# A change to a kernel

A Trainium2 kernel in raw Bass. Each change is traced through the code before it is run; then its result is given, and at the end why.

## The inputs

From the reference program:

~~~python
kernel_name = 'mk_seq_postln_d1_jaxref_r4_b46bf4'
~~~

The reference program's inputs, by name, type and shape:

~~~text
L0_attn_x: float32 [2, 2048, 256]
L0_attn_w_qkv: float32 [768, 256]
L0_attn_w_o: float32 [256, 256]
L0_attn_ln1_g: float32 [256]
L0_attn_ln1_b: float32 [256]
L0_attn_ln2_g: float32 [256]
L0_attn_ln2_b: float32 [256]
L0_attn_mlp_w1: float32 [1024, 256]
L0_attn_mlp_b1: float32 [1024]
L0_attn_mlp_w2: float32 [256, 1024]
L0_attn_mlp_b2: float32 [256]
L0_ffn_wqkv: float32 [2, 256, 1536]
L0_ffn_q_scale: float32 [2, 64]
L0_ffn_k_scale: float32 [2, 64]
L0_ffn_wo: float32 [2, 512, 256]
L0_ffn_ln_g: float32 [2, 256]
L0_ffn_ln_b: float32 [2, 256]
L0_ffn_w1: float32 [2, 256, 1364]
L0_ffn_b1: float32 [2, 1364]
L0_ffn_w2: float32 [2, 682, 256]
L0_ffn_b2: float32 [2, 256]
~~~

## The kernel

This version passes the check below. Parts that the changes do not touch are left out, as marked.

~~~python
from contextlib import ExitStack
import concourse.bass as bass
import numpy as np
from concourse import mybir
F32 = mybir.dt.float32
F32R = mybir.dt.float32r
ALU = mybir.AluOpType
ACT = mybir.ActivationFunctionType
AX = mybir.AxisListType
P = 128
B, SEQ, D = 2, 2048, 256
TOK = B * SEQ
NCH = TOK // P
U = 4
ITERS = NCH // U
KD = D // P
GT = 4 * P
NGRP = TOK // GT
LAYERS = 2
# ... lines 20 to 25 left out
        self.NH, self.DH = heads, dim
# ... lines 27 to 34 left out
        self.WCOLS = KD * self.QKV + self.KO * D
# ... lines 36 to 40 left out
ATT_A = Attention(heads=16, dim=16, rows=48, row_step=64, ahead=1)
ATT_B = Attention(heads=8, dim=64, rows=64, row_step=64, ahead=2)
class Mlp:
    def __init__(self, hidden, tile, gated):
        self.H, self.FT, self.gated = hidden, tile, gated
# ... lines 46 to 48 left out
        self.WCOLS = KD * self.IN + self.NF * D
MLP_A = Mlp(4 * D, P, False)
MLP_B = Mlp(int(D * 4 * 2 / 3), 114, True)
WA = max(ATT_A.WCOLS, ATT_B.WCOLS)
WM = max(MLP_A.WCOLS, MLP_B.WCOLS)
def build(nc, io):
    x_state = nc.dram_tensor("x_state", ((LAYERS + 1) * TOK, D), F32, kind="Internal").ap()
# ... lines 56 to 59 left out
    with ctx:
        def sbuf(name, shape, dt=F32, at=ctx):
            return at.enter_context(nc.sbuf_tensor(name, shape, dt))
        def sem(name):
            return ctx.enter_context(nc.semaphore(name))
        bank = [ctx.enter_context(nc.psum_tensor(f"bank{i}", [P, 512], F32)) for i in range(8)]
        work = bank[0:3]
# ... lines 67 to 71 left out
        wm_hi, wm_lo = sbuf("wm_hi", [P, WM], F32R), sbuf("wm_lo", [P, WM], F32R)
        ident = sbuf("ident", [P, P])
        zero_row = sbuf("zero_row", [P, 2, P])
        minus_half = sbuf("minus_half", [P, 16])
# ... lines 76 to 81 stand in the diff
        v_tok = [sbuf(f"v_tok{i}", [P, 512], at=at_ctx) for i in range(U)]
        masked = [sbuf(f"masked{i}", [P, 512], at=at_ctx) for i in range(2)]
        probs = [sbuf(f"probs{i}", [P, 512], at=at_ctx) for i in range(2)]
        pt = [sbuf(f"pt{i}", [P, 512], at=at_ctx) for i in range(2)]
        neg_max = sbuf("neg_max", [P, 16], at=at_ctx)
        row_sum = sbuf("row_sum", [P, 2, 16], at=at_ctx)
        inv_sum = sbuf("inv_sum", [P, 16], at=at_ctx)
        o_tok = sbuf("o_tok", [P, 512], at=at_ctx)
        o_hi, o_lo = sbuf("o_hi", [P, 512], F32R, at_ctx), sbuf("o_lo", [P, 512], F32R, at_ctx)
        y_out = sbuf("y_out", [P, 2, D], at=at_ctx)
        mask = sbuf("mask", [P, 2 * P], at=at_ctx)
        mask0 = sbuf("mask0", [P, 2 * P], at=at_ctx)
        mask0_prev = sbuf("mask0_prev", [P, ITERS, P], at=at_ctx)
        b_ctx = ExitStack()
        rope_in = sbuf("rope_in", [P, U, D], at=b_ctx)
        rope = sbuf("rope", [P, 4, 64], at=b_ctx)
        rope_scale = sbuf("rope_scale", [P, 4, 64], at=b_ctx)
        qk = [sbuf("q_tok", [P, 512], at=b_ctx), sbuf("k_tok", [P, 512], at=b_ctx)]
# ... lines 100 to 111 left out
        stats = sbuf("stats", [P, 6], at=a_ctx)
        mean_var = sbuf("mean_var", [P, 2], at=a_ctx)
        var_eps = sbuf("var_eps", [P, 1], at=a_ctx)
        rstd = sbuf("rstd", [P, 1], at=a_ctx)
        q_stack = sbuf("q_stack", [P, 16, 4, 16], F32R, a_ctx)
        k_stack = sbuf("k_stack", [P, 16, 4, 16], F32R, a_ctx)
        q_t_a = sbuf("q_t_a", [P, ATT_A.NT, P], F32R, a_ctx)
        k_t_a = sbuf("k_t_a", [P, ATT_A.NT, (U + 1) * P], F32R, a_ctx)
# ... lines 120 to 138 stand in the diff
        g_sum = [sbuf(f"g_sum{i}", [P, 4, D], at=m_ctx) for i in range(2)]
        g_new = sbuf("g_new", [P, 4, D], at=m_ctx)
        g_fin = sbuf("g_fin", [P, 4, D], at=m_ctx)
        m_ctx.close()
        consts_loaded = sem("consts_loaded")
# ... lines 144 to 146 left out
        wa_loaded, wm_loaded = sem("wa_loaded"), sem("wm_loaded")
        wa_split, wm_split = sem("wa_split"), sem("wm_split")
        wa_hi_done, wm_hi_done = sem("wa_hi_done"), sem("wm_hi_done")
        def sems(prefix, names):
# ... lines 151 to 169 stand in the diff
                if not isinstance(v, int):
                    eng.lower_val(v)
# ... lines 172 to 195 left out
        def sp_attention(sp, c, S, layer):
            gated = c is ATT_B
            def load(n_local, slot):
                rows = bass.ds(n_local * P, P) if not isinstance(n_local, int) else slice(n_local * P, n_local * P + P)
                if c is ATT_A:
                    sp.dma_start(x_in[:, slot, 0:2, :].rearrange("p a d -> p (a d)"),
                                 io["x"][rows, :]).then_inc(S[f"load{slot}"], 16)
                    return
                srow = bass.ds(layer * TOK + n_local * P, P)
                hrow = bass.ds(layer * (TOK + P) + n_local * P, P)
                s = S[f"load{slot}"]
                sp.dma_start(x_in[:, slot, 0:3:2, :], x_state[srow, :].rearrange("p (a d) -> p a d", a=2)).then_inc(s, 16)
                sp.dma_start(x_in[:, slot, 1, :], x_state_sh[hrow, :]).then_inc(s, 16)
                sp.dma_start(rope_in[:, slot, :], io["rope"][rows, :]).then_inc(s, 16)
            def prologue(base):
# ... lines 211 to 219 left out
                else:
                    sp.dma_start(mask[:], io["mask_b"]).then_inc(S["params"], 16)
                    sp.dma_start(mask0[:], io["mask_b"]).then_inc(S["params"], 16)
                    sp.dma_start(mask0_prev[:], io["mask_b0"]).then_inc(S["params"], 16)
                    sp.dma_start(rope_scale[:].rearrange("p a d -> p (a d)"),
                                 io["rope_scale"][bass.ds(layer * P, P), :]).then_inc(S["params"], 16)
# ... lines 226 to 232 left out
            def step(g, e, j, g_local, more):
                sp.wait_ge(S["y_ready"], g + 1)
                rows = bass.ds(g_local * P, P) if not isinstance(g_local, int) else slice(g_local * P, g_local * P + P)
                hrows = bass.ds(g_local * P + 1, P) if not isinstance(g_local, int) else \
                    slice(g_local * P + 1, g_local * P + 1 + P)
                sp.dma_start(x_mid[rows, :], y_out[:, e % 2, :]).then_inc(S[f"store{e % 2}"], 16)
                if gated:
# ... lines 240 to 245 stand in the diff
                sp.wait_ge(S[f"store{e}"], n * (NCH // 2) + n if layer is None else
# ... lines 247 to 275 stand in the diff
                                   1 if layer is None else layer + 2)
            base = 0 if layer is None else layer * NGRP
            def store(t_local, t):
                s = S["store"]
                if c is MLP_A:
                    sp.wait_ge(S["fin_ready"], t + 1)
                    sp.dma_start(token_rows(x_state, t_local * GT), g_fin[:]).then_inc(s, 16)
                    sp.dma_start(token_rows(x_state_sh, t_local * GT + 1, slice(0, P)), g_fin[:, :, P:D]).then_inc(s, 16)
                    return
                sp.dma_start(token_rows(x_state, (layer + 1) * TOK + t_local * GT), g_new[:]).then_inc(s, 16)
                sp.dma_start(token_rows(x_state_sh, (layer + 1) * (TOK + P) + t_local * GT + 1, slice(0, P)),
                             g_new[:, :, P:D]).then_inc(s, 16)
                sp.wait_ge(S["fin_ready"], t + 1)
                sp.dma_start(token_rows(io["out"], t_local * GT), g_fin[:]).then_inc(S["out_store"], 16)
            n = 32
            with sp.Fori(0, NGRP // 2 - 1) as i:
                t0 = sp.snap(i * 2) if layer is None else sp.snap(layer * NGRP + i * 2)
# ... lines 293 to 298 stand in the diff
                store(NGRP - 2 + e, base + NGRP - 2 + e)
            sp.wait_ge(S["store"], base * n + (n * NGRP + n))
            if c is MLP_B:
                sp.wait_ge(S["out_store"], base * 16 + (16 * NGRP + 16))
            at = SEQ if c is MLP_A else (layer + 1) * (TOK + P) + SEQ
            r = slice(at, at + 1) if isinstance(at, int) else bass.ds(at, 1)
            sp.dma_start(x_state_sh[r, :], zero_row[0:1, 1, :]).then_inc(zero_rows_stored, 16)
        @block.sync
        def _(sp):
            for e in range(2):
                sp.sem_inc(SA[f"store{e}"], 16)
                sp.sem_inc(SB[f"store{e}"], 32)
            sp.sem_inc(MA["store"], 32)
            sp.sem_inc(MB["store"], 32)
# ... lines 313 to 323 stand in the diff
                sp_attention(sp, ATT_B, SB, layer)
                sp_mlp(sp, MLP_B, MB, layer)
# ... lines 326 to 330 left out
        def pe_attention(pe, c, S, layer):
# ... lines 332 to 336 left out
            def project(n, part, n_before=None):
                if part == 0:
                    pe.wait_ge(S["h_hi"], n + 1)
                    pe.wait_ge(S["h_lo"], n + 1)
                if c is ATT_A:
# ... lines 342 to 344 left out
                    done = S[["q_proj", "v_proj"][part]]
                else:
# ... lines 347 to 349 left out
                    done = S[["q_proj", "k_proj", "v_proj"][part]]
# ... lines 351 to 353 left out
                mm.then_inc(done, 1)
            def transpose_x(m, slot):
                if c is ATT_A:
                    pe.wait_ge(S["z_ready"], m + 1)
                    src = z[:, :]
                else:
                    pe.wait_ge(S[f"load{slot}"], load_count(c, m, slot))
                    src = x_in[:, slot, 0:2, :].rearrange("p a d -> p (a d)")
                for k in range(KD):
                    mm = nc.tensor.transpose(work[1][:, k * P:k * P + P], src[:, k * P:k * P + P], ident[:])
                mm.then_inc(S["xt_ready"], 1)
            def transpose_tiles(bank_, source, tile0, done):
                for i in range(4):
                    mm = nc.tensor.transpose(bank_[:, i * P:i * P + P], source[:, (tile0 + i) * P:(tile0 + i + 1) * P],
                                             ident[:])
# ... lines 369 to 376 stand in the diff
                    pe.wait_ge(S["kt_copied"], n * 2 + (part - 1))
                src = (k_stack if part < 2 else q_stack)[:].rearrange("p h s d -> p (h s d)").bitcast(F32)
                transpose_tiles(work[1 + part % 2], src, 4 * (part % 2), S["kt_ready" if part < 2 else "qt_ready"])
            def transpose_qk(n, projected):
                for i, (rotated, squared, done) in enumerate((("q_rot", "q_squared", "qt_ready"),
                                                              ("k_rot", "k_squared", "kt_ready"))):
                    if projected is not None:
                        pe.wait_ge(S[squared], projected + 1)
# ... lines 385 to 406 left out
            def value_pair(g, e, p):
                by, k, per = evacuator(c, p)
# ... lines 409 to 449 left out
            def step_a(g, e, j, g_local, more):
                for p in range(c.NP):
# ... lines 452 to 461 left out
                    if p == 0:
                        pe.wait_ge(S["v_copied"], g + 1)
# ... lines 464 to 474 left out
                        transpose_x(g + 2, (e + 2) % U)
# ... lines 476 to 481 stand in the diff
                for p in range(c.NP):
# ... lines 483 to 487 left out
                    if p == 0:
                        pe.wait_ge(S["v_copied"], g + 1)
# ... lines 490 to 497 left out
                if more[1]:
# ... lines 499 to 506 stand in the diff
        def evacuator(c, p):
# ... lines 508 to 514 stand in the diff
            w2_lo = wm_lo[:, KD * c.IN:c.WCOLS].rearrange("p (k n) -> p k n", k=c.NF)
            h_banks, xt_banks = bank[0:4], bank[4:6]
            y_banks = [bank[6:8], bank[2:4]]
            def transpose_z(t):
                pe.wait_ge(S["z_ready"], t + 1)
                for k in range(KD):
                    for i in range(4):
                        mm = nc.tensor.transpose(xt_banks[k][:, i * P:i * P + P], g_z[:, i, k * P:k * P + P], ident[:])
                mm.then_inc(S["xt_ready"], 1)
            def hidden(t, f, steady):
                r = c.rows[f]
                if c.gated:
                    if f >= 2:
                        pe.wait_ge(S["hid_ready"], t * c.NF + (f - 1))
# ... lines 529 to 542 left out
            def down(t, half):
                for f in range(c.NF):
                    r = c.rows[f]
                    if half == 0:
                        pe.wait_ge(S["u_hi"], t * c.NF + (f + 1))
                        if c.gated:
                            pe.wait_ge(S[["u_lo_dve", "u_lo_pool"][f % 2]], t * 3 + (f // 2 + 1))
# ... lines 550 to 555 left out
                mm.then_inc(S["y_ready"], 1)
            def group(t, more, steady=True):
                pe.wait_ge(S["h_hi"], t + 1)
                pe.wait_ge(S["h_lo"], t + 1)
                for f in range(c.NF):
                    hidden(t, f, steady)
                if more:
                    transpose_z(t + 1)
# ... lines 564 to 571 stand in the diff
                group(pe.snap(i + 0) if layer is None else pe.snap(layer * NGRP + i), True)
            group(base + (NGRP - 1), False)
        @block.tensor
        def _(pe):
            pe.wait_ge(consts_loaded, 16)
            pe_attention(pe, ATT_A, SA, None)
# ... lines 578 to 593 left out
        def dve_attention(v, c, S, layer):
# ... lines 595 to 599 left out
            def layer_norm_stats(m, slot):
                v.wait_ge(S[f"load{slot}"], load_count(c, m, slot))
                nc.vector.bn_stats(stats[:], x_in[:, slot, 0:2, :].rearrange("p a d -> p (a d)")).then_inc(S["ln_stats"], 1)
                wait_apart(v, (S["ln_stats"], m + 1))
                nc.vector.bn_aggr(mean_var[:], stats[:]).then_inc(S["ln_aggr"], 1)
                v.wait_ge(S["ln_aggr"], m + 1)
                nc.vector.tensor_scalar_add(var_eps[:], mean_var[:, 1:2], EPS).then_inc(S["ln_var"], 1)
            def normalize(m, slot):
                v.wait_ge(S["ln_rstd"], m + 1)
                nc.vector.tensor_scalar(z[:], x_in[:, slot, 0:2, :].rearrange("p a d -> p (a d)"), mean_var[:, 0:1], rstd[:], ALU.subtract,
                                        ALU.mult).then_inc(S["z_ready"], 1)
            def h_transposed(m):
                v.wait_ge(S["xt_ready"], m + 1)
                if c is ATT_A:
                    for k in range(KD):
                        ins = nc.vector.tensor_scalar(h32[:, k * P:k * P + P], work[1][:, k * P:k * P + P],
                                                      vec_a[:, k:k + 1], vec_a[:, 2 + k:3 + k], ALU.mult, ALU.add)
                    ins.then_inc(S["h32_ready"], 1)
                else:
                    v.wait_ge(S["h_hi"], m + 1)
# ... lines 620 to 633 stand in the diff
                                        ALU.add).then_inc(S["norm2_part"], 1)
                if i == 1:
                    v.wait_ge(S["norm2_part"], 2 * n + 2)
# ... lines 637 to 643 stand in the diff
            def scale_rotated(n):
                for i, summed, done in ((0, "q_parts", "q_rot"), (1, "k_parts", "k_rot")):
                    v.wait_ge(S[summed], 4 * n + 4)
                    v.wait_ge(S["rnorm_ready"], n + 1)
                    r = rnorm[:, 8 * i:8 * i + 8].unsqueeze(2).to_broadcast([P, c.NH, c.DH])
                    nc.vector.tensor_tensor(heads(rot[i][:]), heads(cos_part[i][:]), r, ALU.mult).then_inc(S[done], 1)
            def copy_q_t(n, half=0):
                v.wait_ge(S["qt_ready"], n * c.TB + (half + 1))
                q_t = q_t_a if c is ATT_A else q_t_b
                nc.vector.tensor_copy(q_t[:, 4 * half:4 * half + 4, :].rearrange("p t q -> p (t q)"),
                                      work[1 + half][:]).then_inc(S["qt_copied"], 1)
# ... lines 655 to 668 left out
            def copy_probs(g, p):
                by, k, per = evacuator(c, p)
# ... lines 671 to 688 left out
            def add_residual(g, e):
                v.wait_ge(S["wo_ready"], g + 1)
                per = 16 if c is ATT_A else 32
# ... lines 692 to 727 left out
            def step_a(g, e, j, g_local, more):
                before, ms = (e - 1) % U, (e + 2) % U
                for p in range(c.NP):
# ... lines 731 to 754 left out
                    if p == 6:
                        if more[1]:
# ... lines 757 to 765 stand in the diff
                for p in range(c.NP):
                    copy_probs(g, p)
# ... lines 768 to 773 left out
                    if p == 2 and more[2]:
                        norms(n, 1)
# ... lines 776 to 781 stand in the diff
                    it = layer * ITERS + (j + 2)
                normalize_heads(g, e)
                if more[1]:
                    mask_pair(g + 1, (e + 1) % U, 0, it)
                split_o(g)
                if more[1]:
# ... lines 788 to 793 stand in the diff
            x = qk[i][:].rearrange("p (h d) -> p h d", d=64)
            half = 32
            def table(a, lo, hi):
                return rope[:, a, lo:hi].unsqueeze(1).to_broadcast([P, 8, hi - lo])
            engine.tensor_tensor(cos_part[i][:].rearrange("p (h d) -> p h d", d=64), x, table(2 * i, 0, 64),
                                 ALU.mult).then_inc(done, 1)
            s = squares[i][:].rearrange("p (h d) -> p h d", d=64)
# ... lines 801 to 809 stand in the diff
                return g_in[slot][:, i, 0:2, :].rearrange("p a d -> p (a d)")
            def norm_stats(t, slot):
                v.wait_ge(S[f"load{slot}"], m_load_count(c, t, slot))
                for i in range(4):
                    ins = nc.vector.bn_stats(g_stats[:, i, :], ln_in(slot, i))
                ins.then_inc(S["stats"], 1)
                wait_apart(v, (S["stats"], t + 1))
                for i in range(4):
                    ins = nc.vector.bn_aggr(g_mv[:, i, :], g_stats[:, i, :])
                ins.then_inc(S["aggr"], 1)
                v.wait_ge(S["aggr"], t + 1)
                nc.vector.tensor_scalar_add(g_ve[:], g_mv[:, :, 1], EPS).then_inc(S["var"], 1)
            def normalize(t, slot):
                v.wait_ge(S["rstd"], t + 1)
                for i in range(4):
                    ins = nc.vector.tensor_scalar(g_z[:, i, :], ln_in(slot, i), g_mv[:, i, 0:1],
                                                  g_rstd[:, i:i + 1], ALU.subtract, ALU.mult)
                ins.then_inc(S["z_ready"], 1)
            def gain_bias(t):
                v.wait_ge(S["xt_ready"], t + 1)
                for k in range(KD):
                    nc.vector.tensor_scalar(g_h32[:, k, :], bank[4 + k][:], vec[:, g0c + k:g0c + k + 1],
                                            vec[:, g0c + 2 + k:g0c + 3 + k], ALU.mult, ALU.add).then_inc(S["h32_ready"], 1)
            def value(t, f):
# ... lines 834 to 839 left out
                nc.vector.scalar_tensor_tensor(hid[f % 2][0:r, :], bank[(2 * f + 1) % 4][0:r, :], vec[0:r, 4 + f:5 + f],
                                               gate[f % 2][0:r, :], ALU.add, ALU.mult).then_inc(S["hid_ready"], 1)
            def low(t, f):
# ... lines 843 to 845 left out
                if c.gated:
                    v.wait_ge(S["hid_ready"], t * c.NF + (f + 1))
                nc.vector.tensor_tensor(u_lo[0:r, f, :], src[f % 2][0:r, :], u_hi[0:r, f, :].bitcast(F32),
                                        ALU.subtract).then_inc(S["u_lo_dve"], 1)
            def second_product(t, slot):
                v.wait_ge(S["res_ready"], t + 1)
                if c is MLP_B:
                    v.wait_ge(S["store"], t * 32 + 32)
                for i in range(4):
                    if i % 2 == 0:
                        v.wait_ge(S["y_ready"], t * 2 + (i // 2 + 1))
                    y = bank[(6, 7, 2, 3)[i]]
# ... lines 858 to 863 stand in the diff
                for i in range(4):
                    ins = nc.vector.bn_stats(f_stats[:, i, :], g_sum[slot][:, i, :])
# ... lines 866 to 872 left out
            def finish(t, slot):
                if c is MLP_A:
                    v.wait_ge(S["store"], t * 32 + 32)
                else:
                    v.wait_ge(S["out_store"], t * 16 + 16)
# ... lines 878 to 882 left out
            def group(t, slot, more, steady=True):
                for f in range(c.NF):
# ... lines 885 to 894 left out
                    if f == 2 and more:
                        norm_stats(t + 1, 1 - slot)
                    if f == 4 and more:
                        normalize(t + 1, 1 - slot)
                if more:
# ... lines 900 to 909 stand in the diff
                for e in range(2):
                    group(t0 + e, 1 - e, True)
# ... lines 912 to 923 left out
        def split_high(a, hi, loaded, hi_done, cols, i, before):
            a.wait_ge(loaded, before * 16 + 16)
            at = piece(cols, i)
            nc.scalar.activation(hi[:, at], w_raw[:, at], ACT.Copy).then_inc(hi_done, 1)
        def act_attention(a, c, S, layer):
            k_t = k_t_a if c is ATT_A else k_t_b
            if c is ATT_A:
# ... lines 931 to 937 stand in the diff
                    a.wait_ge(S["h32_ready"], m + 1)
                    nc.scalar.activation(h_hi[:], h32[:], ACT.Copy).then_inc(S["h_hi"], 1)
                else:
                    a.wait_ge(S["xt_ready"], m + 1)
                    nc.scalar.activation(h_hi[:], work[1][:, 0:D], ACT.Copy).then_inc(S["h_hi"], 1)
            def copy_qkv(n, slot, part, steady=True):
# ... lines 944 to 954 stand in the diff
                    return
# ... lines 956 to 964 stand in the diff
                    nc.scalar.activation(v_tok[slot][:], work[0][:], ACT.Copy).then_inc(S["v_copied"], 1)
            def copy_k_t(n, slot, half=0):
                a.wait_ge(S["kt_ready"], n * c.TB + (half + 1))
                src = work[(1 + half) if c is ATT_A else 2][:].rearrange("p (t q) -> p t q", q=P)
# ... lines 969 to 971 left out
                nc.scalar.activation(k_t[:, rows, (slot + 1) * P:(slot + 2) * P], src, ACT.Copy).then_inc(S["kt_copied"], 1)
# ... lines 973 to 982 left out
            def copy_probs(g, p):
                by, k, per = evacuator(c, p)
# ... lines 985 to 1012 left out
            def step_a(g, e, j, g_local, more):
                ns = (e + 1) % U
                for p in range(c.NP):
# ... lines 1016 to 1028 left out
                        split_mlp_high(pieces_of_step(c, j, e)[p - 2])
                    if p == 6 and more[2]:
# ... lines 1031 to 1036 stand in the diff
                    copy_probs(g, p)
                    if p + 2 < c.NP:
# ... lines 1039 to 1047 left out
                    exponentials(g + 1, e + 1, 0)
                if more[3]:
# ... lines 1050 to 1057 stand in the diff
                nc.scalar.activation(g_h_hi[:], g_h32[:], ACT.Copy).then_inc(S["h_hi"], 1)
            def gates(t, f):
                r = c.rows[f]
                if c.gated:
                    a.wait_ge(S["in_ready"], t * (2 * c.NF) + (2 * f + 1))
                    if f >= 2:
                        a.wait_ge(S["hid_ready"], t * c.NF + (f - 1))
                    src = bank[(2 * f) % 4]
                else:
                    a.wait_ge(S["in_ready"], t * c.NF + (f + 1))
                    if f >= 2:
                        a.wait_ge(S["u_lo_dve"], t * c.NF + (f - 1))
                    src = bank[f % 4]
                nc.scalar.activation(gate[f % 2][0:r, :], src[0:r, :], ACT.Gelu,
                                     bias=vec[0:r, b0 + f:b0 + f + 1]).then_inc(S["gate_ready"], 1)
            def high(t, f):
                r = c.rows[f]
                src = hid if c.gated else gate
                a.wait_ge(S["hid_ready"] if c.gated else S["gate_ready"], t * c.NF + (f + 1))
                if f == 0:
                    pass
                nc.scalar.activation(u_hi[0:r, f, :], src[f % 2][0:r, :], ACT.Copy).then_inc(S["u_hi"], 1)
            def group(t, more, splits=False):
                gates(t, 0)
                for f in range(c.NF):
                    if f + 1 < c.NF:
                        gates(t, f + 1)
                    high(t, f)
                    for i in range(2 * f, min(SPLIT, 2 * f + 2)) if splits else []:
                        split_high(a, wa_hi, wa_loaded, wa_hi_done, ATT_B.WCOLS, i, 1 if layer is None else layer + 2)
# ... lines 1088 to 1094 stand in the diff
            group(base + (NGRP - 1), False)
        @block.scalar
        def _(a):
            act_attention(a, ATT_A, SA, None)
            act_mlp(a, MLP_A, MA, None)
# ... lines 1100 to 1102 left out
        def pool_attention(pool, c, S, layer):
            def set_start(base):
                wait_apart(pool, (S["load0"], 16 if layer is None else layer * (48 * ITERS) + 48))
                if c is ATT_B:
                    nc.gpsimd.memset(k_t_b[:, :, 0:P], 0.0).then_inc(S["phase_set"], 1)
                else:
                    nc.gpsimd.memset(q_stack[:].rearrange("p h s d -> p (h s d)").bitcast(F32), 0.0)
                    nc.gpsimd.memset(k_stack[:].rearrange("p h s d -> p (h s d)").bitcast(F32), 0.0).then_inc(
# ... lines 1111 to 1114 left out
                nc.gpsimd.tensor_tensor(rstd[:], var_eps[:], minus_half[:, 0:1], ALU.pow).then_inc(S["ln_rstd"], 1)
            def h_low(m):
                pool.wait_ge(S["h_hi"], m + 1)
                nc.gpsimd.tensor_tensor(h_lo[:], h32[:], h_hi[:].bitcast(F32), ALU.subtract).then_inc(S["h_lo"], 1)
# ... lines 1119 to 1133 left out
                nc.gpsimd.tensor_tensor(rnorm[:], norm2c[:], minus_half[:], ALU.pow).then_inc(S["rnorm_ready"], 1)
                pool.wait_ge(S["k_parts"], 4 * n + 3)
                nc.gpsimd.tensor_tensor(cos_part[1][:], cos_part[1][:], squares[1][:], ALU.add).then_inc(S["k_parts"], 1)
            def prologue(base):
# ... lines 1138 to 1143 left out
                else:
                    pool.wait_ge(S["params"], layer * 64 + 64)
# ... lines 1146 to 1149 left out
            def step(g, e, j, g_local, more):
# ... lines 1151 to 1154 left out
                elif more[2]:
                    tables(g + 2, (e + 2) % U, True)
# ... lines 1157 to 1163 stand in the diff
                pool.wait_ge(S["var"], t + 1)
                nc.gpsimd.tensor_tensor(g_rstd[:], g_ve[:], minus_half[:, 0:4], ALU.pow).then_inc(S["rstd"], 1)
            def h_low(t):
                pool.wait_ge(S["h_hi"], t + 1)
                nc.gpsimd.tensor_tensor(g_h_lo[:], g_h32[:], g_h_hi[:].bitcast(F32), ALU.subtract).then_inc(S["h_lo"], 1)
            def residual(t, slot, steady):
                pool.wait_ge(S[f"load{slot}"], m_load_count(c, t, slot))
# ... lines 1171 to 1178 left out
            def low(t, f):
                r = c.rows[f]
                pool.wait_ge(S["u_hi"], t * c.NF + (f + 1))
                nc.gpsimd.tensor_tensor(u_lo[0:r, f, :], hid[f % 2][0:r, :], u_hi[0:r, f, :].bitcast(F32),
                                        ALU.subtract).then_inc(S["u_lo_pool"], 1)
# ... lines 1184 to 1186 left out
            def group(t, slot, more, before=True, steady=True):
# ... lines 1188 to 1195 left out
                if c.gated:
                    low(t, 5)
# ... lines 1198 to 1206 stand in the diff
                t0 = pool.snap(i * 2 + 2) if layer is None else pool.snap(layer * NGRP + i * 2 + 2)
                for e in range(2):
                    group(t0 + e, e, True)
            group(base + (NGRP - 2), 0, True)
            for i in range(SPLIT):
                split_low(pool, nc.gpsimd, wa_lo, wa_hi, wa_hi_done, wa_split, ATT_B.WCOLS, i,
# ... lines 1213 to 1222 left out
def contraction_tiles(w, tile=P):
# ... lines 1224 to 1226 left out
    for i in range(tiles):
        part = w[i * tile:(i + 1) * tile]
# ... lines 1229 to 1246 left out
def rope_tables():
# ... lines 1248 to 1253 left out
    base = ((half + np.float32(0.4 * dim)) / np.float32(1.4 * dim)).astype(np.float32)
    power = ((t - SEQ // 2) / np.float32(window // 2)).astype(np.float32)
    scale = np.power(base[None, :], power[:, None]).astype(np.float32)
# ... lines 1257 to 1260 left out
def kernel(L0_attn_x, L0_attn_w_qkv, L0_attn_w_o, L0_attn_ln1_g, L0_attn_ln1_b, L0_attn_ln2_g, L0_attn_ln2_b,
# ... lines 1262 to 1296 left out
    arrays, io = {}, {}
    for name, arr in data.items():
        arrays[f"in_{name}"] = np.ascontiguousarray(arr)
        io[name] = nc.dram_tensor(f"in_{name}", arrays[f"in_{name}"].shape, F32, kind="ExternalInput").ap()
    io["out"] = nc.dram_tensor("out_x", (TOK, D), F32, kind="ExternalOutput").ap()
# ... lines 1302 to 1304 left out
~~~

## The check

Each version is built for the chip and then run in the instruction-level simulator with its race detector on. The run must end, and the outputs must be finite and agree with the reference within bounds. A version can fail by a data race, a semaphore race, a deadlock, NaN or inf, wrong values, a read of memory that it has not written, or a refusal by the build. The simulator fills memory that was never written with NaN and refuses most reads of bytes that still belong to an earlier tile.

## Change 1, to the kernel above

~~~diff
--- before.py
+++ after.py
@@ -76,6 +76,14 @@
         vec_a = sbuf("vec_a", [P, 16])
         vec_b = sbuf("vec_b", [P, 16])
         row_b2 = sbuf("row_b2", [P, D])
+        g_in = [sbuf(f"g_in{i}", [P, 4, 3, P]) for i in range(2)]
+        g_z = sbuf("g_z", [P, 4, D])
+        g_stats = sbuf("g_stats", [P, 4, 6])
+        g_mv = sbuf("g_mv", [P, 4, 2])
+        g_ve = sbuf("g_ve", [P, 4])
+        g_rstd = sbuf("g_rstd", [P, 4])
+        g_h32 = sbuf("g_h32", [P, KD, GT])
+        g_h_hi, g_h_lo = sbuf("g_h_hi", [P, KD, GT], F32R), sbuf("g_h_lo", [P, KD, GT], F32R)
         at_ctx = ExitStack()
         x_in = sbuf("x_in", [P, U, 3, P], at=at_ctx)
         h_hi, h_lo = sbuf("h_hi", [P, D], F32R, at_ctx), sbuf("h_lo", [P, D], F32R, at_ctx)
@@ -120,19 +128,11 @@
         a_ctx.close()
         at_ctx.close()
         m_ctx = ExitStack()
-        g_in = [sbuf(f"g_in{i}", [P, 4, 3, P], at=m_ctx) for i in range(2)]
         g_old = [sbuf(f"g_old{i}", [P, 4, D], at=m_ctx) for i in range(2)]
-        g_z = sbuf("g_z", [P, 4, D], at=m_ctx)
-        g_stats = sbuf("g_stats", [P, 4, 6], at=m_ctx)
-        g_mv = sbuf("g_mv", [P, 4, 2], at=m_ctx)
-        g_ve = sbuf("g_ve", [P, 4], at=m_ctx)
-        g_rstd = sbuf("g_rstd", [P, 4], at=m_ctx)
         f_stats = sbuf("f_stats", [P, 4, 6], at=m_ctx)
         f_mv = sbuf("f_mv", [P, 4, 2], at=m_ctx)
         f_ve = sbuf("f_ve", [P, 4], at=m_ctx)
         f_rstd = sbuf("f_rstd", [P, 4], at=m_ctx)
-        g_h32 = sbuf("g_h32", [P, KD, GT], at=m_ctx)
-        g_h_hi, g_h_lo = sbuf("g_h_hi", [P, KD, GT], F32R, m_ctx), sbuf("g_h_lo", [P, KD, GT], F32R, m_ctx)
         gate = [sbuf(f"gate{i}", [P, GT], at=m_ctx) for i in range(2)]
         hid = [sbuf(f"hid{i}", [P, GT], at=m_ctx) for i in range(2)]
         u_hi, u_lo = sbuf("u_hi", [P, 8, GT], F32R, m_ctx), sbuf("u_lo", [P, 8, GT], F32R, m_ctx)
@@ -151,19 +151,21 @@
             return {n: sem(f"{prefix}_{n}") for n in names.split()}
         att_names = """load0 load1 load2 load3 store0 store1 params phase_set
             ln_stats ln_aggr ln_var ln_rstd z_ready xt_ready h32_ready h_hi h_lo
-            q_proj k_proj v_proj q_hi k_hi q_lo k_lo q_copied k_copied v_copied q_squared k_squared norm2_part norm2_ready rnorm_ready
+            q_proj k_proj v_proj qk_hi qk_lo v_copied q_squared k_squared norm2_part norm2_ready rnorm_ready
             rope_ready q_parts k_parts q_rot k_rot qt_ready kt_ready qt_copied kt_copied
             mask0_ready scores_ready masked_ready probs_ready pt_ready pt_dve pt_act pv_done
             inv_ready o_ready ot_ready o_hi o_lo wo_ready y_ready"""
         SA = sems("a", " ".join(n for n in att_names.split() if n not in
-                                "k_proj q_copied k_copied q_squared k_squared norm2_part norm2_ready rnorm_ready rope_ready q_parts k_parts q_rot k_rot".split()))
+                                "k_proj q_squared k_squared norm2_part norm2_ready rnorm_ready rope_ready q_parts k_parts q_rot k_rot".split()))
         SB = sems("b", " ".join(n for n in att_names.split() if n not in
-                                "ln_stats ln_aggr ln_var ln_rstd z_ready h32_ready q_hi k_hi q_lo k_lo".split()))
-        mlp_names = """load0 load1 store out_store params stats aggr var rstd z_ready xt_ready h32_ready h_hi h_lo
+                                "ln_stats ln_aggr ln_var ln_rstd z_ready h32_ready qk_hi qk_lo".split()))
+        mlp_names = """load0 load1 old0 old1 store out_store params stats aggr var rstd z_ready xt_ready h32_ready h_hi h_lo
             in_ready gate_ready hid_ready u_hi u_lo_dve u_lo_pool y_ready y_added res_ready
             f_sum f_stats f_aggr f_var f_rstd fin_ready"""
-        MA = sems("ma", " ".join(n for n in mlp_names.split() if n not in ("hid_ready", "u_lo_pool")))
+        MA = sems("ma", " ".join(n for n in mlp_names.split() if n not in ("hid_ready", "u_lo_pool", "out_store")))
         MB = sems("mb", mlp_names)
+        def next_mlp(c):
+            return MLP_A if c is ATT_A else MLP_B
         def wait_apart(eng, *waits):
             values = [(s, v if isinstance(v, int) else eng.snap(v)) for s, v in waits]
             for _, v in values:
@@ -240,6 +242,12 @@
                     sp.dma_start(x_mid_sh[hrows, :], y_out[:, e % 2, P:D]).then_inc(S[f"store{e % 2}"], 16)
                 if not isinstance(j, int) or j < ITERS - 1:
                     load(g_local + U, e)
+                elif e == 0:
+                    n, used = (32 if gated else 16), 2 * GT // P // 2
+                    for i in range(2):
+                        sp.wait_ge(S[f"store{i}"], n * used + n if layer is None else
+                                   layer * (n * (NCH // 2)) + (n * used + n))
+                    sp_mlp(sp, next_mlp(c), MA if c is ATT_A else MB, layer, opening=True)
             attention_loop(sp, c, layer, prologue, step)
             n = 32 if gated else 16
             for e in range(2):
@@ -247,29 +255,34 @@
                            layer * (n * (NCH // 2)) + (n * (NCH // 2) + n))
             if gated:
                 sp.dma_start(x_mid_sh[SEQ:SEQ + 1, :], zero_row[0:1, 1, :]).then_inc(zero_rows_stored, 16)
-        def sp_mlp(sp, c, S, layer):
+        def sp_mlp(sp, c, S, layer, opening=False):
             def token_rows(ap, start, cols=slice(0, D)):
                 r = bass.ds(start, GT) if not isinstance(start, int) else slice(start, start + GT)
                 return ap[r, cols].rearrange("(c p) d -> p c d", p=P)
+            def load_old(t_local, slot):
+                sp.dma_start(g_old[slot][:], token_rows(io["x"] if c is MLP_A else x_state, t_local * GT)).then_inc(
+                    S[f"old{slot}"], 16)
             def load(t_local, slot):
                 s = S[f"load{slot}"]
                 halves = [g_in[slot][:, :, i, :] for i in range(3)]
                 if c is MLP_A:
                     sp.dma_start(g_in[slot][:, :, 0:2, :].rearrange("p c a d -> p c (a d)"),
                                  token_rows(x_mid, t_local * GT)).then_inc(s, 16)
-                    sp.dma_start(g_old[slot][:], token_rows(io["x"], t_local * GT)).then_inc(s, 16)
                     return
                 sp.dma_start(halves[0], token_rows(x_mid, t_local * GT, slice(0, P))).then_inc(s, 16)
                 sp.dma_start(halves[1], token_rows(x_mid_sh, t_local * GT, slice(0, P))).then_inc(s, 16)
                 sp.dma_start(halves[2], token_rows(x_mid, t_local * GT, slice(P, D))).then_inc(s, 16)
-                sp.dma_start(g_old[slot][:], token_rows(x_state, t_local * GT)).then_inc(s, 16)
-            load(0, 0)
-            if c is MLP_A:
-                sp.dma_start(row_b2[:], io["b2_a"]).then_inc(S["params"], 16)
-            else:
-                sp.dma_start(row_b2[:], io["b2_b"][bass.ds(layer * P, P), :]).then_inc(S["params"], 16)
-                sp.dma_start(vec_b[:], io["vec_b"][bass.ds(layer * P, P), :]).then_inc(S["params"], 16)
-            load(1, 1)
+            if opening:
+                load(0, 0)
+                if c is MLP_A:
+                    sp.dma_start(row_b2[:], io["b2_a"]).then_inc(S["params"], 16)
+                else:
+                    sp.dma_start(vec_b[:], io["vec_b"][bass.ds(layer * P, P), :]).then_inc(S["params"], 16)
+                    sp.dma_start(row_b2[:], io["b2_b"][bass.ds(layer * P, P), :]).then_inc(S["params"], 16)
+                load(1, 1)
+                return
+            load_old(0, 0)
+            load_old(1, 1)
             if c is MLP_B:
                 sp.wait_ge(zero_rows_stored, layer * 32 + 32)
             load_attention_weights(sp, io["w_att_b"][0:P, :] if c is MLP_A else io["w_att_b"][P:2 * P, :],
@@ -293,6 +306,7 @@
                 for e in range(2):
                     sp.wait_ge(S["f_sum"], t0 + (e + 1))
                     load(i * 2 + e + 2, e)
+                    load_old(i * 2 + e + 2, e)
                     store(i * 2 + e, t0 + e)
             for e in range(2):
                 sp.wait_ge(S["f_sum"], base + (NGRP - 1 + e))
@@ -313,11 +327,11 @@
             sp.sem_inc(MB["out_store"], 16)
             sp.dma_start(ident[:], io["ident"]).then_inc(consts_loaded, 16)
             sp.wait_ge(consts_set, 1)
-            sp_attention(sp, ATT_A, SA, None)
             sp.dma_start(x_mid_sh[0:1, :], zero_row[0:1, 0, :]).then_inc(first_zero_stored, 16)
             for l in range(LAYERS + 1):
                 at = l * (TOK + P)
                 sp.dma_start(x_state_sh[at:at + 1, :], zero_row[0:1, 0, :]).then_inc(first_zero_stored, 16)
+            sp_attention(sp, ATT_A, SA, None)
             sp.wait_ge(first_zero_stored, 16 * (LAYERS + 2))
             sp_mlp(sp, MLP_A, MA, None)
             with sp.Fori(0, LAYERS) as layer:
@@ -369,8 +383,7 @@
                 mm.then_inc(done, 1)
             def transpose_stack(n, part):
                 if part == 0:
-                    pe.wait_ge(S["q_lo"], n + 1)
-                    pe.wait_ge(S["k_lo"], n + 1)
+                    pe.wait_ge(S["qk_lo"], 2 * n + 2)
                 elif part == 1:
                     pe.wait_ge(S["v_copied"], n + 1)
                 else:
@@ -476,6 +489,7 @@
                 if not more[1]:
                     value_pair(g, e, c.NP - 1)
                     output(g, more)
+                    pe_mlp(pe, next_mlp(c), MA, layer, opening=True)
                     out_project(g)
             def step(g, e, j, g_local, more):
                 n = g + c.AHEAD
@@ -499,8 +513,11 @@
                     score_pair(g + 1, (e + 1) % U, 1)
                 if more[c.AHEAD + 1]:
                     transpose_x(n + 1, (e + c.AHEAD + 1) % U)
+                if not more[1]:
+                    pe_mlp(pe, next_mlp(c), MB, layer, opening=True)
                 out_project(g)
             attention_loop(pe, c, layer, prologue, step_a if c is ATT_A else step)
+            pe.wait_ge(S["y_ready"], NCH if layer is None else layer * NCH + NCH)
         def load_count(c, n, slot):
             per = 16 if c is ATT_A else 48
             return (n - slot) * (per // U) + per
@@ -508,7 +525,7 @@
             if c is ATT_A:
                 return ("pt_dve", p // 2, 4) if p % 2 == 0 else ("pt_act", p // 2, 4)
             return ("pt_dve", 0, 1) if p == 0 else ("pt_act", p - 1, 3)
-        def pe_mlp(pe, c, S, layer):
+        def pe_mlp(pe, c, S, layer, opening=False):
             w1_hi = wm_hi[:, 0:KD * c.IN].rearrange("p (k n) -> p k n", k=KD)
             w1_lo = wm_lo[:, 0:KD * c.IN].rearrange("p (k n) -> p k n", k=KD)
             w2_hi = wm_hi[:, KD * c.IN:c.WCOLS].rearrange("p (k n) -> p k n", k=c.NF)
@@ -564,8 +581,9 @@
                 down(t, 0)
                 down(t, 1)
             base = 0 if layer is None else pe.snap(layer * NGRP)
-            transpose_z(base)
-            pe.wait_ge(consts_loaded, 16)
+            if opening:
+                transpose_z(base)
+                return
             pe.wait_ge(wm_split, SPLIT if layer is None else layer * SPLIT + 2 * SPLIT)
             group(base, True, False)
             with pe.Fori(1, NGRP - 1) as i:
@@ -620,14 +638,13 @@
                     nc.vector.tensor_tensor(h_lo[:], work[1][:, 0:D], h_hi[:].bitcast(F32),
                                             ALU.subtract).then_inc(S["h_lo"], 1)
             def split_qk_low(n):
-                v.wait_ge(S["k_hi"], n + 1)
-                v.wait_ge(S["q_hi"], n + 1)
+                v.wait_ge(S["qk_hi"], 2 * n + 2)
                 q_src = work[1][:, 0:256].rearrange("p (h d) -> p h d", d=c.DH)
                 k_src = work[1][:, 256:512].rearrange("p (h d) -> p h d", d=c.DH)
                 nc.vector.scalar_tensor_tensor(q_stack[:, :, 2, :], q_src, c.DH ** -0.5, q_stack[:, :, 0, :].bitcast(F32),
-                                               ALU.mult, ALU.subtract).then_inc(S["q_lo"], 1)
+                                               ALU.mult, ALU.subtract).then_inc(S["qk_lo"], 1)
                 nc.vector.tensor_tensor(k_stack[:, :, 1, :], k_src, k_stack[:, :, 0, :].bitcast(F32),
-                                        ALU.subtract).then_inc(S["k_lo"], 1)
+                                        ALU.subtract).then_inc(S["qk_lo"], 1)
             def norms(n, i):
                 v.wait_ge(S[["q_squared", "k_squared"][i]], n + 1)
                 nc.vector.tensor_reduce(norm2[:, 8 * i:8 * i + 8], heads(squares[i][:]), AX.X,
@@ -637,7 +654,7 @@
                     nc.vector.tensor_scalar_max(norm2c[:], norm2[:], 1e-24).then_inc(S["norm2_ready"], 1)
             def rotate_q(n):
                 v.wait_ge(S["rope_ready"], n + 1)
-                v.wait_ge(S["q_copied"], n + 1)
+                v.wait_ge(S["q_squared"], n + 1)
                 rotate(nc.vector, 0, S["q_parts"])
                 v.wait_ge(S["q_parts"], 4 * n + 3)
                 nc.vector.tensor_tensor(cos_part[0][:], cos_part[0][:], squares[0][:], ALU.add).then_inc(S["q_parts"], 1)
@@ -757,9 +774,12 @@
                             copy_q_t(g + 1, 1)
                         if more[2]:
                             h_transposed(g + 2)
+                    if not more[1] and p in (5, 7):
+                        dve_mlp(v, next_mlp(c), MA, layer, opening=(p - 5) // 2)
                 if not more[1]:
                     normalize_heads(g, e)
                     split_o(g)
+                    dve_mlp(v, next_mlp(c), MA, layer, opening=2)
                     add_residual(g, e)
             def step(g, e, j, g_local, more):
                 n, m, ms = g + c.AHEAD, g + c.AHEAD + 1, (e + c.AHEAD + 1) % U
@@ -776,6 +796,8 @@
                         rotate_q(n)
                     if p == 3 and more[1]:
                         copy_q_t(g + 1)
+                    if not more[1] and p in (0, 3):
+                        dve_mlp(v, next_mlp(c), MB, layer, opening=p // 3)
                 it = None
                 if e == U - 1 and more[1]:
                     make_mask0(j + 1)
@@ -788,6 +810,8 @@
                     mask_pair(g + 1, (e + 1) % U, 1)
                 if more[c.AHEAD + 1]:
                     h_transposed(m)
+                if not more[1]:
+                    dve_mlp(v, next_mlp(c), MB, layer, opening=2)
                 add_residual(g, e)
             attention_loop(v, c, layer, prologue, step_a if c is ATT_A else step)
         def rotate(engine, i, done):
@@ -801,9 +825,9 @@
             engine.tensor_tensor(s[:, :, 0:half], x[:, :, half:64], table(2 * i + 1, 0, half), ALU.mult).then_inc(done, 1)
             engine.tensor_tensor(s[:, :, half:64], x[:, :, 0:half], table(2 * i + 1, half, 64), ALU.mult).then_inc(done, 1)
         def m_load_count(c, t, slot):
-            per = 32 if c is MLP_A else 64
+            per = 16 if c is MLP_A else 48
             return (t - slot) * (per // 2) + per
-        def dve_mlp(v, c, S, layer):
+        def dve_mlp(v, c, S, layer, opening=None):
             vec = vec_a if c is MLP_A else vec_b
             g0c = 4 if c is MLP_A else 0
             def ln_in(slot, i):
@@ -858,6 +882,7 @@
                     nc.vector.tensor_tensor(g_new[:, i, :], y[:, 0:D], g_sum[slot][:, i, :],
                                             ALU.add).then_inc(S["y_added"], 1)
                 v.wait_ge(S["y_added"], t * 4 + 4)
+                v.wait_ge(S[f"old{slot}"], (t - slot) * 8 + 16)
                 nc.vector.tensor_tensor(g_sum[slot][:], g_new[:], g_old[slot][:], ALU.add).then_inc(S["f_sum"], 1)
             def finish_stats(t, slot):
                 v.wait_ge(S["f_sum"], t + 1)
@@ -900,10 +925,15 @@
                     gain_bias(t + 1)
                 second_product(t, slot)
             base = 0 if layer is None else v.snap(layer * NGRP)
-            v.wait_ge(S["params"], 16 if layer is None else layer * 32 + 32)
-            norm_stats(base, 0)
-            normalize(base, 0)
-            gain_bias(base)
+            if opening == 0:
+                norm_stats(base, 0)
+            if opening == 1:
+                normalize(base, 0)
+            if opening == 2:
+                v.wait_ge(S["params"], 16 if layer is None else layer * 32 + 32)
+                gain_bias(base)
+            if opening is not None:
+                return
             group(base, 0, True, False)
             with v.Fori(0, NGRP // 2 - 1) as i:
                 t0 = v.snap(i * 2 + 1) if layer is None else v.snap(layer * NGRP + i * 2 + 1)
@@ -931,7 +961,7 @@
                 for i in range(SPLIT):
                     split_high(a, wa_hi, wa_loaded, wa_hi_done, c.WCOLS, i, 0)
             def split_mlp_high(i):
-                split_high(a, wm_hi, wm_loaded, wm_hi_done, (MLP_A if c is ATT_A else MLP_B).WCOLS, i,
+                split_high(a, wm_hi, wm_loaded, wm_hi_done, next_mlp(c).WCOLS, i,
                            0 if layer is None else layer + 1)
             def h_high(m):
                 if c is ATT_A:
@@ -944,11 +974,10 @@
                 if c is ATT_A:
                     if part == 0:
                         a.wait_ge(S["q_proj"], n + 1)
-                        for i, scale, out, done in ((0, c.DH ** -0.5, q_stack[:, :, 0:2, :], "q_hi"),
-                                                    (1, 1.0, k_stack[:, :, 0:3:2, :], "k_hi")):
+                        for i, scale, out in ((0, c.DH ** -0.5, q_stack[:, :, 0:2, :]), (1, 1.0, k_stack[:, :, 0:3:2, :])):
                             src = work[1][:, i * 256:i * 256 + 256].rearrange("p (h d) -> p h d", d=c.DH)
                             nc.scalar.activation(out, src.unsqueeze(2).to_broadcast([P, c.NH, 2, c.DH]), ACT.Copy,
-                                                 scale=scale).then_inc(S[done], 1)
+                                                 scale=scale).then_inc(S["qk_hi"], 1)
                     elif part == 1:
                         a.wait_ge(S["v_proj"], n + 1)
                         nc.scalar.activation(v_tok[slot][:, 0:c.OC], work[2][:, 0:c.OC], ACT.Copy).then_inc(S["v_copied"], 1)
@@ -956,9 +985,9 @@
                 if part < 2:
                     if steady:
                         a.wait_ge(S[["q_parts", "k_parts"][part]], 4 * n)
-                    proj, copied, squared = (("q_proj", "q_copied", "q_squared"), ("k_proj", "k_copied", "k_squared"))[part]
+                    proj, squared = (("q_proj", "q_squared"), ("k_proj", "k_squared"))[part]
                     a.wait_ge(S[proj], n + 1)
-                    nc.scalar.activation(qk[part][:], work[1 + part][:], ACT.Copy).then_inc(S[copied], 1)
+                    nc.scalar.activation(qk[part][:], work[1 + part][:], ACT.Copy)
                     nc.scalar.activation(squares[part][:], work[1 + part][:], ACT.Square).then_inc(S[squared], 1)
                 else:
                     a.wait_ge(S["v_proj"], n + 1)
@@ -1031,6 +1060,7 @@
                         h_high(g + 2)
                 if not more[1]:
                     o_high(g)
+                    act_mlp(a, next_mlp(c), MA, layer, opening=True)
             def step(g, e, j, g_local, more):
                 n, ns = g + 2, (e + 2) % U
                 for p in range(c.NP):
@@ -1050,8 +1080,10 @@
                     h_high(g + 3)
                 if more[1]:
                     exponentials(g + 1, e + 1, 1)
+                else:
+                    act_mlp(a, next_mlp(c), MB, layer, opening=True)
             attention_loop(a, c, layer, prologue, step_a if c is ATT_A else step)
-        def act_mlp(a, c, S, layer):
+        def act_mlp(a, c, S, layer, opening=False):
             vec, b0 = (vec_a, 8) if c is MLP_A else (vec_b, 10)
             def h_high(t):
                 a.wait_ge(S["h32_ready"], t * KD + KD)
@@ -1088,7 +1120,9 @@
                 if more:
                     h_high(t + 1)
             base = 0 if layer is None else a.snap(layer * NGRP)
-            h_high(base)
+            if opening:
+                h_high(base)
+                return
             with a.Fori(0, NGRP - 2) as i:
                 group(a.snap(i + 0) if layer is None else a.snap(layer * NGRP + i), True)
             group(base + (NGRP - 2), True, True)
@@ -1157,7 +1191,7 @@
                     rotate_k(g + 2, True)
                 for i in pieces_of_step(c, j, e):
                     split_low(pool, nc.gpsimd, wm_lo, wm_hi, wm_hi_done, wm_split,
-                              (MLP_A if c is ATT_A else MLP_B).WCOLS, i, 0 if layer is None else layer + 1)
+                              next_mlp(c).WCOLS, i, 0 if layer is None else layer + 1)
             attention_loop(pool, c, layer, prologue, step)
         def pool_mlp(pool, c, S, layer):
             def inverse_std(t):
@@ -1198,9 +1232,9 @@
                 if more:
                     h_low(t + 1)
             base = 0 if layer is None else pool.snap(layer * NGRP)
-            pool.wait_ge(S["params"], 16 if layer is None else layer * 32 + 32)
             inverse_std(base)
             h_low(base)
+            pool.wait_ge(S["params"], 16 if layer is None else layer * 32 + 32)
             group(base, 0, True, False, False)
             group(base + 1, 1, True, True, False)
             with pool.Fori(0, NGRP // 2 - 2) as i:
~~~

### Trace

1. Hunks in order.
 - g_in, g_z, g_stats, g_mv, g_ve, g_rstd, g_h32, g_h_hi, g_h_lo move from `m_ctx` (overlaid with attention buffers) to the permanent context.
 - Semaphores: q_hi/k_hi become qk_hi, q_lo/k_lo become qk_lo, and q_copied/k_copied go. old0 and old1 are new, and MA loses out_store.
 - sp: the last attention steps open the MLP loads, and g_old loads get their own semaphore. The first zero rows are stored before `sp_attention`.
 - pe: `transpose_z(base)` moves before the last `out_project`, and a y_ready wait is added after the loop.
 - dve: opening parts 0, 1, 2 run inside the last step. rotate_q waits q_squared.
 - act: `h_high(base)` moves into the last step.
 - pool: the params wait moves behind inverse_std and h_low.

2. Space. The moved buffers per partition are: g_in 2·4·3·128·4 = 12288; g_z 4096; stats 96+32+16+16 = 160; g_h32 2·512·4 = 4096; hi and lo 8192. That is 28832 bytes. They leave the MLP overlay and sit beside the attention overlay, so the peak grows by at most 28832. WM: MLP_B has H = 682, so IN is about 1364, NF 6, and WCOLS about 2·1364+6·256 = 4264; MLP_A gives 2·1024+8·256 = 4096. wm_hi and wm_lo take about 34 KiB. For ATT_B, QKV is 1536 and KO 4, so WCOLS is 3072+1024 = 4096, and the wa pair takes 32 KiB. Further allocations stand on left-out lines, so the total cannot be formed. The printed attention buffers are near 6 KiB (x_in) + 8 (v_tok) + 12 (masked, probs, pt) + 6 (o) + 2 (y_out) + 4 (masks) + mask0_prev 4 KiB, then B's rope and qk parts, about 70 KiB in all. With 66 KiB of weights, w_raw near 17 KiB and 28 KiB moved, this is about 180 KiB of 208. No refusal shows.

3. sp ordering at the end of attention A. The opening call stands in the `elif e == 0` branch, for the last j, after the store of g = NCH−4 = 28. `used` = 2·512//128//2 = 4, and the wait is store{i} ≥ 16·4+16 = 80. The initial sem_inc is 16 and each store adds 16, so 80 means four stores on each parity, token tiles 0 to 7. load(0) and load(1) read x_mid rows 0 to 1023, tiles 0 to 7. Could a later store fill the count? Step e issues after y_ready, and y_out is reused only after the store wait on left-out DVE lines; 80 is reached at g = 7 while the counter now stands near 16+15·16 = 256. Later increments could meet the count only if stores on a parity overlap, and DVE reuses y_out[e%2] only after the previous store on it. Closed.

4. The same for B, n = 32: layer·(32·16)+(32·4+32) = 160, with two DMAs per store. load(0) reads x_mid_sh rows 0 to 511 and load(1) 512 to 1023; tile i stores rows i·128+1 up, so rows through 1023 come from tiles 0 to 7. Row 0 comes from `first_zero_stored`, awaited before sp_mlp A. The row SEQ = 2048 zero belongs to batch two and load(4), which comes after `sp.wait_ge(zero_rows_stored, layer*32+32)` in the non-opening part. Closed.

5. Does row SEQ get overwritten by tile 15's shifted store (rows 1921 to 2048)? The zero store after the loop follows the wait for all stores, an order this change leaves alone.

6. Reuse of g_in across phases. For layer 1, load(0) opening rewrites g_in[0] that MLP_B of layer 0 read. sp had waited f_sum for the last groups before its final stores, and attention's y_ready follows. The residual reading g_in on pool precedes f_sum through res_ready. norm_stats and normalize readers precede on DVE. For row_b2, its reader is the left-out pool residual or DVE; it too precedes f_sum. For vec_b in MLP_B, gates on ACT read it before y_ready. The row_b2/vec_b DMAs come later than all that. What about MLP_A's final g_in readers when MLP_B opens? Same chain.

7. MLP_A params: vec_a arrives under a left-out attention load; dve's `gain_bias` with g0c 4 reads vec_a, loaded for attention since `h_transposed` reads it. The params wait is kept at opening 2 on DVE: 16 for A, 32 per layer for B, row_b2 and vec_b both. ACT gates read vec_b through h32_ready, itself after that wait. Pool waits before `group`. Closed.

8. PE opening in attention A. `transpose_z` writes xt_banks = bank[4:6] after `z_ready ≥ base+1`. During attention, `work = bank[0:3]`, and banks 3 to 7 serve scores, pt and pv on left-out lines. At the call in step_a, value_pair(last) and `output(g, more)` are issued first, so scores are finished. Who still reads banks 4 and 5? mask_pair and copy_probs of the last pairs. In A, `output` comes before the MLP opening, and its o transposes need o_ready from `normalize_heads`, after DVE's last copy_probs. ACT's own pt copies precede PE's value_pair by pt_act. If output's transposed o sits in bank 4 or 5, the copies in o_high and split_o would still read it while transpose_z writes. PE needs only z_ready there, which DVE gives at p == 7, before normalize_heads. Does anything order the o copies before transpose_z? `out_project` carries those waits, but it comes after.

9. Which bank holds o^T decides this, on left-out lines (409 to 449). The code calls `work[0]` to `work[2]` the projection banks. The DVE order at the end is normalize_heads, split_o, opening 2, add_residual. gain_bias reads bank 4 and 5, after split_o on one queue. The final step has no projection to do, and A's o transposes can lie anywhere; the bank is unknown.

10. B's place: the opening follows left-out lines, standing where `transpose_x(n+1)` stands for other steps, directly before out_project. z_ready opening 1 comes at p == 3 in DVE's loop, after copy_probs(3). out_project's bank is also unseen, but it is only written after transpose_z on PE, and gain_bias on DVE precedes add_residual, so no two DVE accesses contest it. If out_project wrote bank 4 or 5 it would overwrite z^T; unseen.

11. Deadlock test. sp opens loads after y_ready ≥ 29, at e = 0 of the last trip. DVE p == 5 of g = 31 waits load0, due long before. PE's last transpose_z needs z_ready, which needs rstd from pool: inverse_std(base) stands in pool_mlp, after pool's attention loop. Pool's last trip contains split_low pieces needing wm_hi_done from ACT, in `pieces_of_step(c, j, e)`, given at p−2 of ACT's steps, no circular need on the opening. ACT h_high waits h32_ready from DVE opening 2, which waits xt_ready from PE; PE reaches transpose_z after output, needing o_ready, which DVE gives in normalize_heads before opening 2. split_o precedes opening 2 and o_high precedes act's opening, so out_project is fed. DVE normalize at opening 1 waits rstd; pool's last step needs nothing from DVE after p = 7 in print. No cycle.

12. Removed waits. split_qk_low waited k_hi and q_hi at n+1; now qk_hi ≥ 2n+2, both from ACT, which is in order. qk_lo has two DVE incs, 2n+2. Could ACT's n+1 increments meet 2n+2 early? 2n+2 demands all of tile n. rotate_q waited q_copied and now q_squared, the later ACT instruction. rotate reads qk[0], written by the un-incremented Copy; ScalarE is strict FIFO, and the Square's completion follows. rotate_k on pool stands on left-out lines 1119 to 1133; if it still waited k_copied, a KeyError would follow, yet the diff shows rotate_k unaltered. Before the change its wait could have been k_squared, needed anyway since rotate writes squares[1]. PE's and norms' lines use k_squared. Nothing printed uses a removed name.

13. MA loses out_store: sem_inc(MB["out_store"]) only; `finish` and the final wait use it only for MLP_B. Legal.

14. g_old: MLP overlay remains. load_old(0,0) runs after sp_attention returns, past all store waits for the final y_out. But g_old overlays attention buffers such as x_in, h_hi, v_tok: readers on all engines finished? y_ready = last add_residual is after out_project; the final stores prove it. Pool's last k/q work is earlier. old waits: (t−slot)·8+16: t = 0, 16; t = 2, 32; t = 14 gives 72 − 0… (14)·8+16 = 128 = 8 loads. NGRP = 8, base layer·8: slot 0 gets 4 loads of 16 = 64 per layer = 8·8. Exact. m_load_count A: t = 2 gives 2·8+16 = 32; B: 2·24+48 = 96. Exact.

15. Other m_ctx writers, g_sum by pool residual, gate by ACT, hid: they start only after pe `group`, preceded by the new `y_ready ≥ NCH` wait; pool's residual waits h_hi-led order, params and load0. Does its g_sum write overlay a buffer still read by the last attention step? h_low follows ACT's h_high(base), after split_o on DVE. But out_project on PE may still read o_hi and o_lo, and add_residual still reads x_in and writes y_out, with sp then storing it. g_sum lies at offset past g_old (8 KiB), f_*, gate, hid (8), u_hi, u_lo (32 KiB): about 48 KiB in. The attention overlay puts x_in 0–6, h 6–8, v_tok 8–16, masked, probs, pt 16–28, o 28–34, y_out 34–36, masks to about 42 KiB; g_sum lies past them, in phase buffers whose readers finished by the last scores and are covered via o_ready. Closed by layout. f_* is written after f_sum.

16. ACT `gates` write gate at 8+ KiB, over v_tok; they wait in_ready after PE's y_ready wait. Closed.

17. Weighing. The riskiest access is transpose_z into bank[4:6] inside the last step, with the o and y banks on unseen lines; printed order gives h32 reads after split_o, and nothing printed shows a conflict. The other counts agree. A pass is the likelier forecast, with a data race in the banks next.

Verdict before the run: it passes the check (chance of passing: 66 in 100).

### Result

The version failed with a data race.

~~~text
RaceCondition: Single-core race (core 0)
WRITE(u_lo) without proper synchronization with prior op READ(y_out) that updates a_store0 to 272, but this WRITE only waited on a_store0 >= 256. The prior op is SDMA packets on HWDGE queue of SP (qSPDynamicHW) engines 0,1,2,3,4,5,6,7,8,9,10,11,12,13,14,15 (#76 on engine 0).
Prior Instruction I-181 :  SP DMACopy wait:S[a_y_ready]>=31 out=[dt.float32@x_mid_set+983040:[[256, 128], [1, 256]]] in=[dt.float32@y_out_set:[[512, 128], [1, 256]]] queue=qSPDynamicHW mode=Copy oob_is_err=True cce_op=AluOpType.bypass single_packet=False ant_dge_precooked=True  update:S[a_store0]+=16
Current Instruction I-6275 : DVE TensorTensor wait:S[ma_u_hi]>=2 out=[dt.float32r@u_lo_set+512:[[4096, 128], [1, 512]]] in=[dt.float32@gate1_set:[[512, 128], [1, 512]], dt.float32@u_hi_set+512:[[4096, 128], [1, 512]]] op=AluOpType.subtract  update:S[ma_u_lo_dve]++1
~~~

## Trying a fix

DVE's `low(t, 1)` writes `u_lo` while SP's store for g = 30, `wait:S[a_y_ready]>=31`, may still read `y_out`. That store takes `a_store0` to 16 + 16·16 = 272. The writer's 256 is one store short. By the printed sizes `u_lo[:, 1]` lies on `y_out`. Formerly the MLP loads were issued after SP's final store waits, so `load0` carried that order to DVE. The opening moves them before the last stores, and the added PE wait on `y_ready` proves that `y_out` was written, not that it was read out. A repair that leaves `u_lo` on `y_out` must order both final stores before the `u_lo` writers, DVE and, in MLP_B, Pool. All follow `u_hi`, `gate_ready` and `in_ready` from PE's first group, so waiting on PE serves both layers and keeps the openings early.

~~~diff
--- before.py
+++ after.py
@@ -519,4 +519,8 @@
             attention_loop(pe, c, layer, prologue, step_a if c is ATT_A else step)
             pe.wait_ge(S["y_ready"], NCH if layer is None else layer * NCH + NCH)
+            per_store = 16 if c is ATT_A else 32
+            for e in range(2):
+                pe.wait_ge(S[f"store{e}"], per_store * (NCH // 2) + per_store if layer is None else
+                           layer * (per_store * (NCH // 2)) + (per_store * (NCH // 2) + per_store))
         def load_count(c, n, slot):
             per = 16 if c is ATT_A else 48
~~~

PE now waits for 272 on each A store semaphore and for layer·512 + 544 on each B one, the totals SP itself awaits. Those stores depend on `out_project`, already issued, so no cycle arises. `in_ready`, ACT and `u_hi` pass the order on to DVE and Pool. SP's final wait still guards `g_old`. The remaining risk is B's opening, which the failing run may not have reached: its transposes go to banks 4 and 5, whose last users stand on left-out lines. Chance of passing: 82 in 100.

The patched version passed the check.

The run confirms that PE's two store waits order the final reads of `y_out` before the `u_lo` writes, in both layers' code; no chip ran it. The openings stay early. The patch cures the fault, yet PE's first group also waits, though its first matmuls touch no overlaid bytes: that overlap is given up. The change's `y_ready` wait before them is now implied by the `store1` wait, as SP issues the store of g = 31 only after `y_ready` has reached the same count. No other printed place needs mending.

## Why change 1 failed

A buffer may be overlaid only when its last reader has finished. The read of a DMA on SP's queue, as all are here, is shown finished by that DMA's own full semaphore count, or by a later DMA's full count where that DMA writes behind the read in every ring that the read used. The `u_lo` write of the message had neither. The rule comes from the code's semaphores. The Trainium skill's architecture page calls unsynchronised access to one memory a real hazard, and its DMA page makes the full count the sign that a transfer has landed.

Before the change, SP's full store waits stood ahead of `load(0, 0)`; the opening waits cover four stores on each parity only. `load_old` still follows the full wait, but DVE waits on `old` in `second_product`, after `low`. A chip could store wrong `x_mid` rows; not run.

The trace in hindsight. Step 15 went wrong. It raised the question, "`add_residual` still reads `x_in` and writes `y_out`, with sp then storing it", then tested only `g_sum`, which it called "Closed by layout", and `f_*`. Its own figures, `y_out` at 34–36 KiB and `u_hi`, `u_lo` ending near 48 KiB, put `u_lo` on `y_out`; `low` was not checked.

Step 14's final store waits do order `load_old`, which is what it asked about; they order SP and whatever waits on `old`, while the `low` of the message waits on `u_hi`. Step 16's use of PE's `y_ready` holds for `gate` over `v_tok`, but that wait says nothing of SP's read of `y_out`. The printed allocations and `sp.wait_ge(S[f"store{i}"], n * used + n ...` showed the overlap and the short wait before the run.

Step 14 did misplace `g_old`: its 8192 bytes cover `x_in`, `h_hi` and `h_lo`, and `v_tok` starts after them. Step 2 gives the masks 4 KiB beside `mask0_prev`, but `mask` and `mask0` take 1024 bytes each; the space verdict does not turn on it.

The bank race feared in steps 8 to 10 and 17 concerns accesses inside the last attention steps, which the patched version keeps ahead of its new waits; its run reported none.

To carry over. When loads that carried a phase's completion are issued earlier, list every outstanding DMA read of overlaid bytes on SP's queue and check, byte range by byte range, that each compute instruction first writing there is ordered, directly or through another engine, after a wait for that DMA's own full count, or for the full count of a later DMA that writes behind it in every ring it used. A wait for the buffer's producer does not cover its reader.
